# A change to a kernel

A Trainium2 kernel in raw Bass for eight cores. Each change is traced through the code before it is run; then its result is given, and at the end why.

## The inputs

From the reference program:

~~~python
kernel_name = 'mk_dlrm_tower_d1_rec_r8_9563c3'
~~~

The reference program's inputs, by name, type and shape, before any split over the cores:

~~~text
dense_ctx: float32 [2048, 16]
ids: int32 [2048, 39]
tbl_0: float32 [125000, 16]
tbl_1: float32 [125000, 16]
tbl_2: float32 [1250, 16]
tbl_3: float32 [12500, 16]
tbl_4: float32 [12500, 16]
tbl_5: float32 [12500, 16]
tbl_6: float32 [1000, 16]
tbl_7: float32 [125000, 16]
tbl_8: float32 [12500, 16]
tbl_9: float32 [125000, 16]
tbl_10: float32 [1250, 16]
tbl_11: float32 [1250, 16]
tbl_12: float32 [125000, 16]
tbl_13: float32 [1250, 16]
tbl_14: float32 [12500, 16]
tbl_15: float32 [125000, 16]
tbl_16: float32 [1000, 16]
tbl_17: float32 [125000, 16]
tbl_18: float32 [1250, 16]
tbl_19: float32 [125000, 16]
tbl_20: float32 [125000, 16]
tbl_21: float32 [1000, 16]
tbl_22: float32 [1250, 16]
tbl_23: float32 [12500, 16]
tbl_24: float32 [12500, 16]
tbl_25: float32 [1250, 16]
tbl_26: float32 [12500, 16]
tbl_27: float32 [1250, 16]
tbl_28: float32 [1250, 16]
tbl_29: float32 [1000, 16]
tbl_30: float32 [1250, 16]
tbl_31: float32 [125000, 16]
tbl_32: float32 [1250, 16]
tbl_33: float32 [12500, 16]
tbl_34: float32 [1250, 16]
tbl_35: float32 [1000, 16]
tbl_36: float32 [1250, 16]
tbl_37: float32 [1250, 16]
tbl_38: float32 [125000, 16]
W_top1: float32 [272, 512]
b_top1: float32 [512]
W_top2: float32 [512, 256]
b_top2: float32 [256]
W_top3: float32 [256, 1]
L0_rec_w0: float32 [39, 39, 128]
L0_rec_w1: float32 [39, 64, 128]
L0_rec_w2: float32 [39, 64, 128]
L0_rec_b0: float32 [128]
L0_rec_b1: float32 [128]
L0_rec_b2: float32 [128]
~~~

## The kernel

This version passes the check below.

~~~python
from collections import namedtuple
from contextlib import ExitStack
import concourse.bass as bass
from concourse import mybir
F32 = mybir.dt.float32
F32R = mybir.dt.float32r
I32 = mybir.dt.int32
ALU = mybir.AluOpType
ACT = mybir.ActivationFunctionType
AX_X = mybir.AxisListType.X
CORES = 8
P = 128
FIELDS = 39
D = 16
S = 128
HALF = S // 2
ROWS = 256
CHUNKS = 16
CHUNK_ROWS = [ROWS // CHUNKS] * CHUNKS
ROW0 = [sum(CHUNK_ROWS[:c]) for c in range(CHUNKS)]
RW = CHUNK_ROWS[0]
W = RW * D
JT = 3
T0 = 7
ROWS0 = JT * FIELDS
LAST0 = (JT - 1) * FIELDS
PARTS0 = [range(0, 4), range(4, T0)]
XROWS = 64
TK = 20
GT = 5
PARTS = TK // GT
SPLIT = [3, 2, 3, 2]
MAX_SPLIT = max(SPLIT)
SPLITS = sum(SPLIT)
WHOLES = TK - SPLITS
SPLIT_TILES = [(layer, part * GT + at) for layer in (1, 2) for part in range(PARTS) for at in range(SPLIT[part])]
WHOLE_TILES = [(layer, part * GT + at) for layer in (1, 2) for part in range(PARTS) for at in range(SPLIT[part], GT)]
PRODS = 5
HIGHS = 5
LOWS = 5
AHEAD = 3
FILLS = PARTS * GT // 2
SLOTS = AHEAD * PARTS
LAG = 2
STEP = P // RW
LOOKUPS = -(-FIELDS // STEP)
N_LOOKUPS = CHUNKS * LOOKUPS
LOOKUP0 = [c * LOOKUPS for c in range(CHUNKS)]
AGAIN = -(-(JT * T0 - 1) // STEP)
GATHER_FIRST = 3
GATHER_EACH = 16
WARM = 10
TOP_AT = 9
Group = namedtuple("Group", "layer chunk part")
def lookups(c):
    return [(f0, min(STEP, FIELDS - f0)) for f0 in range(0, FIELDS, STEP)]
SEL0 = STEP * LOOKUPS
SEL_W = HALF + FIELDS + SEL0
PICK_W = FIELDS + (JT - 1) * T0 + T0 - 1
PAIRED = HALF + FIELDS
SEL_PARTS = 7
def sequence():
    order = [Group(0, 0, part) for part in range(len(PARTS0))]
    for c in range(CHUNKS):
        order += [Group(1, c, part) for part in range(PARTS)]
        if c + 1 < CHUNKS:
            order += [Group(0, c + 1, part) for part in range(len(PARTS0))]
        if c:
            order += [Group(2, c - 1, part) for part in range(PARTS)]
    return order + [Group(2, CHUNKS - 1, part) for part in range(PARTS)]
GROUPS = sequence()
INDEX = {g: n for n, g in enumerate(GROUPS)}
def first_of(layer, c):
    return INDEX[Group(layer, c, 0)]
def last_of(layer, c):
    return INDEX[Group(layer, c, (len(PARTS0) if layer == 0 else PARTS) - 1)]
SUBS = [n for n, g in enumerate(GROUPS) if g.layer]
SUB_OF = {n: s for s, n in enumerate(SUBS)}
def subs_until(n):
    return sum(m <= n for m in SUBS)
def tiles_in(g):
    return len(PARTS0[g.part]) if g.layer == 0 else GT
def split_at(layer, part):
    return (layer - 1) * SPLITS + sum(SPLIT[:part])
def whole_at(layer, part):
    return (layer - 1) * WHOLES + sum(GT - many for many in SPLIT[:part])
def build(nc, dense_t_in, ids, table, w0_fwd, w0_swp, w12, small, wt1, wt2, out):
    H1 = wt1.shape[1]
    H2 = wt2.shape[1]
    M1, M2 = H1 // P, H2 // P
    ctx = ExitStack()
    with ctx:
        def sb(name, shape, dt=F32):
            return ctx.enter_context(nc.sbuf_tensor(name, shape, dt))
        def bank(name):
            return ctx.enter_context(nc.psum_tensor(name, [P, 512], F32))
        def sem(name):
            return ctx.enter_context(nc.semaphore(name))
        x0_rows = nc.dram_tensor("x0_rows", (CHUNKS * XROWS * W,), F32, kind="Internal")
        w0_sb = sb("w0_sb", [P, T0, S])
        w_whole = sb("w_whole", [P, 2 * WHOLES, S])
        w_high = sb("w_high", [P, 2 * SPLITS, S], F32R)
        w_low = sb("w_low", [P, 2 * SPLITS, S], F32R)
        ids_sb = sb("ids_sb", [P, 2, N_LOOKUPS], I32)
        rows_sb = sb("rows_sb", [P, N_LOOKUPS], I32)
        emb = sb("emb", [P, N_LOOKUPS, D])
        pair0 = sb("pair0", [P, 2, T0, W])
        x0_three = sb("x0_three", [P, 2, W])
        xh = sb("xh", [P, SLOTS, GT, W])
        prod = sb("prod", [P, PRODS, GT, W])
        high = sb("high", [P, HIGHS, MAX_SPLIT, W], F32R)
        low = sb("low", [P, LOWS, MAX_SPLIT, W], F32R)
        direct01 = sb("direct01", [P, 2, W])
        direct2 = sb("direct2", [P, 2, W])
        sum01 = sb("sum01", [P, ROWS])
        sum2 = sb("sum2", [P, ROWS])
        small_sb = sb("small_sb", [P, small.shape[1]])
        dense_t = sb("dense_t", [D, ROWS])
        wt1_sb = sb("wt1_sb", [P, 2, H1])
        wt1d_sb = sb("wt1d_sb", [D, H1])
        wt2_sb = sb("wt2_sb", [P, M1, H2])
        ident = sb("ident", [P, P])
        sel_sb = sb("sel_sb", [P, SEL_W + PICK_W + RW])
        x0_two = sb("x0_two", [PAIRED, W], F32R)
        h1 = pair0[:, 0, 0:M1, :]
        h2 = pair0[:, 0, M1:M1 + M2, :]
        y_sb = pair0[0:1, 1, 0, :]
        own_row = sel_sb[:, SEL_W + PICK_W:]
        bias_sb = small_sb[:, 0:3]
        bt1_sb = small_sb[:, 3:3 + M1]
        bt2_sb = small_sb[:, 3 + M1:3 + M1 + M2]
        wt3_sb = small_sb[:, 3 + M1 + M2:3 + M1 + 2 * M2].unsqueeze(2)
        PIECES = 2
        stage = [xh[:, 2 * PARTS + i].rearrange("p t w -> p (t w)")[:, 0:SPLITS * S]
                 .rearrange("p (t s) -> p t s", s=S) for i in range(PIECES)]
        placed = xh[:, PARTS]
        picks = low[0:PAIRED].rearrange("p s t w -> p (s t w)")
        pick_xh, pick_pair = picks[:, 0:TK * P], picks[:, TK * P:TK * P + (T0 + 1) * ROWS0]
        w0_swapped = prod[:, PRODS - 1].rearrange("p t w -> p (t w)")[:, 0:T0 * S].rearrange("p (t s) -> p t s", s=S)
        z0, z1, x0_ps, xk1 = bank("z0"), bank("z1"), bank("x0_ps"), bank("xk1")
        late = ctx.enter_context(nc.psum_tensor("z2_xk2", [P, 4 * 512], F32))
        z2 = [late[:, i * 512:(i + 1) * 512] for i in range(2)]
        xk2 = [late[:, i * 512:(i + 1) * 512] for i in range(2, 4)]
        fill_ps = [b[:, 0:2 * W] for b in (x0_ps, z1, xk1, z2[0], z2[1], xk2[0], xk2[1])]
        FILL_BANK = [0, 1, 2, 3, 4, 5, 6, 0, 3, 4]
        FIRST_FILLS = 3
        first_pairs = late[0:ROWS0, 0:T0 * W].rearrange("p (t w) -> p t w", w=W)
        h1_ps = [b[:, 0:ROWS] for b in (z0, z1, xk1, x0_ps)]
        h2_ps = [b[:, 0:ROWS] for b in xk2]
        y_ps = z0[0:1, ROWS:2 * ROWS]
        s_ids = [sem(f"ids_loaded{i}") for i in range(2)]
        s_rows = sem("table_rows_ready")
        s_w0 = sem("w0_loaded")
        s_stage = [sem(f"w_stage_loaded{i}") for i in range(PIECES)]
        s_whole = [sem(f"w_whole_loaded{layer}") for layer in (1, 2)]
        s_ident = sem("identity_made")
        s_selzero = sem("sel_zeroed")
        s_sel = sem("sel_made")
        s_pick = sem("pair_picks_ready")
        s_pickxh = sem("xh_picks_ready")
        s_gather0 = [sem(f"looked_up0_{n}") for n in range(LOOKUPS)]
        s_placed = sem("lookups_placed")
        s_x0col = sem("x0_columns")
        s_x0high = sem("x0_high_ready")
        s_x0low = sem("x0_low_ready")
        s_spread = sem("first_pairs_spread")
        s_three0 = sem("first_x0_three_ready")
        s_fillps = sem("xh_spread")
        s_fill = sem("xh_filled")
        s_small = sem("small_loaded")
        s_w0zero = sem("w0_zeroed")
        s_w0sum = sem("w0_summed")
        s_whigh = sem("w_high_ready")
        s_wlow = sem("w_low_ready")
        s_wzero = sem("w_whole_zeroed")
        s_gather = [sem(f"looked_up{c}") for c in range(CHUNKS)]
        s_x0 = [sem(f"x0_stored{i}") for i in range(2)]
        s_three = [sem(f"x0_three_loaded{i}") for i in range(2)]
        s_pair0 = [sem(f"pair0_loaded{i}") for i in range(2)]
        s_xh = [sem(f"xh_loaded{slot}") for slot in range(SLOTS)]
        s_x0ps = sem("x0_ps_ready")
        s_xk1 = sem("xk1_ready")
        s_xk2 = sem("xk2_ready")
        s_prod = sem("products_made")
        s_high = sem("highs_made")
        s_low = sem("lows_made")
        s_main = sem("groups_summed")
        s_lowsum = sem("lows_summed")
        s_z = [sem(f"z{layer}_read") for layer in range(3)]
        s_red01 = sem("direct01_reduced")
        s_red2 = sem("direct2_reduced")
        s_top = sem("top_weights_loaded")
        s_h1 = sem("h1_products")
        s_h1a = sem("h1_ready")
        s_h2 = sem("h2_products")
        s_h2a = sem("h2_ready")
        s_y = sem("y_products")
        s_ya = sem("y_ready")
        s_out = sem("out_stored")
        block = ctx.enter_context(nc.Block())
        def x0_at(c, field):
            return (c * XROWS + field) * W
        def xh_slot(c, part):
            return (c * PARTS + part) % SLOTS
        def xh_loads(c):
            return 2 * 16 * (c // AHEAD + (c % AHEAD > 0))
        def loads_of(c):
            return (c + 1) // 2
        def z_of(layer, c):
            return (z0, z1, z2[c % 2])[layer][:, 0:W]
        def prod_tiles(n):
            g = GROUPS[n]
            return prod[0:ROWS0 if g.layer == 0 else P, n % PRODS, 0:tiles_in(g), :]
        def prod_sub(s):
            many = SPLIT[GROUPS[SUBS[s]].part]
            return prod[:, SUBS[s] % PRODS, 0:many, :]
        def high_sub(s):
            return high[:, s % HIGHS, 0:SPLIT[GROUPS[SUBS[s]].part], :]
        def low_sub(s):
            return low[:, s % LOWS, 0:SPLIT[GROUPS[SUBS[s]].part], :]
        def piece(i):
            return slice(i * SPLITS, (i + 1) * SPLITS)
        @block.sync
        def _(sp):
            for i, some in enumerate((slice(0, LOOKUPS), slice(LOOKUPS, N_LOOKUPS))):
                sp.dma_start(ids_sb[:, :, some], ids[:, :, some]).then_inc(s_ids[i], 16)
            sp.dma_start(w0_sb[0:ROWS0], w0_fwd).then_inc(s_w0, 16)
            sp.dma_start(w0_swapped[0:ROWS0], w0_swp).then_inc(s_w0, 16)
            for n in range(LOOKUPS):
                sp.wait_ge(s_gather0[n], 16)
            def load_weights(i):
                sp.dma_start(stage[i], w12[:, piece(i), :]).then_inc(s_stage[i], 16)
                sp.dma_start(w_whole[:, i * WHOLES:(i + 1) * WHOLES, :],
                             w12[:, 2 * SPLITS + i * WHOLES:2 * SPLITS + (i + 1) * WHOLES, :]
                             ).then_inc(s_whole[i], 16)
            load_weights(0)
            def store_x0(c):
                sp.wait_ge(s_gather[c], 16 * LOOKUPS)
                full, used = LOOKUPS - 1, RW * lookups(c)[-1][1]
                for field, n0, n1, rows in ((0, 0, full, P), (0, full, LOOKUPS, used), (FIELDS, 0, AGAIN, P)):
                    sp.dma_start(bass.AP(x0_rows, x0_at(c, field) + n0 * P * D, [[D, rows], [P * D, n1 - n0], [1, D]]),
                                 emb[0:rows, LOOKUP0[c] + n0:LOOKUP0[c] + n1, :]).then_inc(s_x0[c % 2], 16)
            def wait_stored(c):
                sp.wait_ge(s_x0[c % 2], 16 * 3 * loads_of(c))
            def load_pair0(c):
                wait_stored(c)
                if c >= 2:
                    sp.wait_ge(s_prod, last_of(0, c - 2) + 1)
                    if c > 2:
                        sp.wait_ge(s_x0ps, c - 2)
                for j in range(JT):
                    sp.dma_start(x0_three[j * FIELDS:(j + 1) * FIELDS, c % 2, :],
                                 bass.AP(x0_rows, x0_at(c, 0), [[W, FIELDS], [1, W]])).then_inc(s_three[c % 2], 16)
                for j in range(JT):
                    sp.dma_start(pair0[j * FIELDS:(j + 1) * FIELDS, c % 2],
                                 bass.AP(x0_rows, x0_at(c, j * T0), [[W, FIELDS], [1, T0 * W]])
                                 ).then_inc(s_pair0[c % 2], 16)
            def load_xh(c, part):
                slot = xh_slot(c, part)
                for lo, field in ((0, 2 * part), (HALF, 2 * part + 1)):
                    sp.dma_start(xh[lo:lo + HALF, slot],
                                 bass.AP(x0_rows, x0_at(c, field * GT), [[0, HALF], [1, GT * W]])
                                 ).then_inc(s_xh[slot], 16)
            store_x0(1)
            load_weights(1)
            for c in range(1, AHEAD):
                load_pair0(c)
                store_x0(c + 1)
                sp.wait_ge(s_x0col, 1)
                if c == AHEAD - 1:
                    sp.wait_ge(s_wlow, PIECES)
                for part in range(PARTS):
                    load_xh(c, part)
            for c in range(3, CHUNKS):
                load_pair0(c)
                if c + 1 < CHUNKS:
                    store_x0(c + 1)
                for part in range(PARTS):
                    sp.wait_ge(s_prod, INDEX[Group(2, c - AHEAD, part)] + 1)
                    load_xh(c, part)
                if c == TOP_AT:
                    sp.dma_start(wt1_sb[:], wt1[0:2 * P, :].rearrange("(k p) m -> p k m", p=P)).then_inc(s_top, 16)
                    sp.dma_start(wt1d_sb[:], wt1[2 * P:2 * P + D, :]).then_inc(s_top, 16)
                    sp.dma_start(wt2_sb[:], wt2.rearrange("(k p) m -> p k m", p=P)).then_inc(s_top, 16)
            sp.wait_ge(s_ya, 1)
            sp.dma_start(out.rearrange("b o -> o b"), y_sb).then_inc(s_out, 16)
            sp.wait_ge(s_out, 16)
        @block.gpsimd
        def _(pool):
            def look_up(at):
                pool.indirect_dma_start(emb[:, at, :], None, table,
                                        bass.IndirectOffsetOnAxis(ap=rows_sb[:, at:at + 1], axis=0)
                                        ).then_inc(s_gather[at // LOOKUPS] if at >= LOOKUPS else s_gather0[at], 16)
            pool.memset(ident[:], 0.0).then_inc(s_ident, 1)
            pool.wait_ge(s_ident, 1)
            pool.affine_select(ident[:], ident[:], [[-1, P]], ALU.not_equal, 1.0, base=0, channel_multiplier=1
                               ).then_inc(s_ident, 1)
            for i, some in enumerate((slice(0, LOOKUPS), slice(LOOKUPS, N_LOOKUPS))):
                pool.wait_ge(s_ids[i], 16)
                pool.tensor_tensor(rows_sb[:, some], ids_sb[:, 0, some], ids_sb[:, 1, some], ALU.add).then_inc(s_rows, 1)
                pool.wait_ge(s_rows, i + 1)
                for n in range(some.start, min(some.stop, GATHER_FIRST * LOOKUPS)):
                    look_up(n)
            at = GATHER_FIRST * LOOKUPS
            for s in range(len(SUBS)):
                pool.wait_ge(s_high, s + 1)
                if s == 0:
                    pool.wait_ge(s_fillps, FILLS)
                if s >= LOWS:
                    pool.wait_ge(s_lowsum, s - LOWS + 1)
                pool.tensor_tensor(low_sub(s), prod_sub(s), high_sub(s).bitcast(F32), ALU.subtract).then_inc(s_low, 1)
                if at < N_LOOKUPS and (s < GATHER_EACH or s % (2 * PARTS) < LOOKUPS):
                    look_up(at)
                    at += 1
        @block.scalar
        def _(act):
            act.wait_ge(s_ids[0], 16)
            act.dma_start(small_sb[:], small).then_inc(s_small, 16)
            act.dma_start(dense_t[:], dense_t_in).then_inc(s_small, 16)
            act.wait_ge(s_sel, SEL_PARTS)
            def pick_from(first, pattern):
                return bass.AP(sel_sb, SEL_W + first, [[SEL_W + PICK_W + RW, PAIRED]] + pattern)
            act.activation(pick_pair[:, 0:ROWS0].rearrange("p (j f) -> p j f", f=FIELDS),
                           pick_from(0, [[0, JT], [1, FIELDS]]), ACT.Copy).then_inc(s_pick, 1)
            act.activation(pick_pair[:, ROWS0:].rearrange("p (t j f) -> p t j f", j=JT, f=FIELDS),
                           pick_from(0, [[1, T0], [T0, JT], [1, FIELDS]]), ACT.Copy).then_inc(s_pick, 1)
            for part in range(PARTS):
                act.activation(pick_xh[:, part * GT * P:(part + 1) * GT * P]
                               .rearrange("p (t h k) -> p t h k", h=2, k=HALF),
                               pick_from(2 * part * GT, [[1, GT], [GT, 2], [0, HALF]]), ACT.Copy).then_inc(s_pickxh, 1)
            def fill(i):
                act.wait_ge(s_fillps, i + 1)
                act.activation(xh[:, 0:PARTS].rearrange("p s t w -> p (s t w)")[:, 2 * i * W:2 * (i + 1) * W],
                               fill_ps[FILL_BANK[i]], ACT.Copy).then_inc(s_fill, 1)
            def split_weights(i):
                act.wait_ge(s_stage[i], 16)
                act.activation(w_high[:, piece(i), :], stage[i], ACT.Copy).then_inc(s_whigh, 1)
            act.wait_ge(s_x0col, 1)
            act.activation(x0_two[:], z1[0:PAIRED, 0:W], ACT.Copy).then_inc(s_x0high, 1)
            act.wait_ge(s_spread, 1)
            act.activation(x0_three[0:ROWS0, 0, :], x0_ps[0:ROWS0, 0:W], ACT.Copy).then_inc(s_three0, 1)
            for i in range(FIRST_FILLS):
                fill(i)
            split_weights(0)
            act.wait_ge(s_small, 2 * 16)
            def relu(dst, layer, c, lo, hi):
                return act.activation(dst, z_of(layer, c)[lo:hi], ACT.Relu, bias=bias_sb[lo:hi, layer:layer + 1])
            def copy_x0(c):
                act.wait_ge(s_three[c % 2], 16 * JT * loads_of(c))
                act.wait_ge(s_prod, last_of(0, c - 1) + 1)
                if c == 1:
                    act.wait_ge(s_fill, FILLS)
                act.activation(x0_ps[0:ROWS0, 0:W], x0_three[0:ROWS0, c % 2, :], ACT.Copy).then_inc(s_x0ps, 1)
            def activate0(c):
                act.wait_ge(s_main, last_of(0, c) + 1)
                if c == 0:
                    act.wait_ge(s_fill, FIRST_FILLS)
                else:
                    act.wait_ge(s_prod, last_of(1, c - 1) + 1)
                relu(xk1[0:HALF, 0:W], 0, c, 0, HALF)
                relu(xk1[HALF:S, 0:W], 0, c, 0, HALF).then_inc(s_xk1, 1)
                if c >= 2:
                    act.wait_ge(s_red01, c - 1)
                relu(direct01[0:HALF, c % 2, :], 0, c, HALF, S).then_inc(s_z[0], 1)
            def activate1(c):
                act.wait_ge(s_lowsum, subs_until(last_of(1, c)))
                if c >= 2:
                    act.wait_ge(s_prod, last_of(2, c - 2) + 1)
                relu(xk2[c % 2][0:HALF, 0:W], 1, c, 0, HALF)
                relu(xk2[c % 2][HALF:S, 0:W], 1, c, 0, HALF).then_inc(s_xk2, 1)
                relu(direct01[HALF:S, c % 2, :], 1, c, HALF, S).then_inc(s_z[1], 1)
            def activate2(c):
                act.wait_ge(s_lowsum, subs_until(last_of(2, c)))
                if c >= 2:
                    act.wait_ge(s_red2, c - 1)
                relu(direct2[:, c % 2, :], 2, c, 0, S).then_inc(s_z[2], 1)
            for n, g in enumerate(GROUPS):
                if g.layer:
                    s = SUB_OF[n]
                    act.wait_ge(s_prod, n + 1)
                    if s >= HIGHS:
                        act.wait_ge(s_main, SUBS[s - HIGHS] + 1)
                        act.wait_ge(s_low, s - HIGHS + 1)
                    act.activation(high_sub(s), prod_sub(s), ACT.Copy).then_inc(s_high, 1)
                for c in range(CHUNKS):
                    if c and n == first_of(0, c) - (3 if c > 1 else 1):
                        copy_x0(c)
                    if n == min(last_of(0, c) + LAG, first_of(1, c) - 1):
                        activate0(c)
                        if c == 0:
                            for i in range(FIRST_FILLS, FILLS):
                                fill(i)
                    if c == 0 and n == last_of(1, 0):
                        split_weights(1)
                    if n == min(last_of(1, c) + LAG + 2, first_of(2, c) - 1):
                        activate1(c)
                    if n == min(last_of(2, c) + LAG + 2, len(GROUPS) - 1):
                        activate2(c)
            for m in range(M1):
                act.wait_ge(s_h1, m + 1)
                act.activation(h1[:, m, :], h1_ps[m], ACT.Relu, bias=bt1_sb[:, m:m + 1]).then_inc(s_h1a, 1)
            for m in range(M2):
                act.wait_ge(s_h2, m + 1)
                act.activation(h2[:, m, :], h2_ps[m], ACT.Relu, bias=bt2_sb[:, m:m + 1]).then_inc(s_h2a, 1)
            act.wait_ge(s_y, 1)
            act.activation(y_sb, y_ps, ACT.Copy).then_inc(s_ya, 1)
        @block.vector
        def _(dve):
            def place(n):
                rows = P if n < LOOKUPS - 1 else RW * lookups(0)[-1][1]
                dve.wait_ge(s_gather0[n], 16)
                dve.tensor_tensor(placed[0:rows, n, :].rearrange("p (b d) -> p b d", d=D),
                                  emb[0:rows, n, :].unsqueeze(1).broadcast_to([rows, RW, D]),
                                  own_row[0:rows].unsqueeze(2).broadcast_to([rows, RW, D]), ALU.mult
                                  ).then_inc(s_placed, 1)
            def low_weights(i):
                dve.wait_ge(s_whigh, i + 1)
                dve.tensor_tensor(w_low[:, piece(i), :], stage[i], w_high[:, piece(i), :].bitcast(F32),
                                  ALU.subtract).then_inc(s_wlow, 1)
                dve.wait_ge(s_whole[i], 16)
                dve.memset(w_whole[HALF:P, (i + 1) * WHOLES - 1, :], 0.0).then_inc(s_wzero, 1)
            dve.memset(sel_sb[:], 0.0).then_inc(s_selzero, 1)
            dve.wait_ge(s_selzero, 1)
            dve.wait_ge(s_ident, 2)
            for dst, groups in ((own_row, "p (g b) -> p b g"), (sel_sb[:, SEL0:SEL0 + STEP], "p (g b) -> p g b"),
                                (sel_sb[:, SEL0 + HALF:SEL0 + HALF + STEP], "p (g b) -> p g b")):
                dve.tensor_reduce(dst, ident[:].rearrange(groups, b=RW), AX_X, ALU.add).then_inc(s_sel, 1)
            for lo, hi in ((0, HALF), (HALF, PAIRED)):
                for at in range(0, PICK_W, FIELDS):
                    many = min(FIELDS, PICK_W - at)
                    dve.tensor_copy(sel_sb[lo:hi, SEL_W + at:SEL_W + at + many], ident[lo:hi, lo:lo + many]
                                    ).then_inc(s_sel, 1)
            dve.wait_ge(s_sel, SEL_PARTS)
            for n in range(LOOKUPS):
                place(n)
            dve.wait_ge(s_x0high, 1)
            dve.tensor_tensor(x0_two[HALF:PAIRED], z1[HALF:PAIRED, 0:W], x0_two[HALF:PAIRED].bitcast(F32),
                              ALU.subtract).then_inc(s_x0low, 1)
            dve.wait_ge(s_w0, 32)
            dve.memset(w0_swapped[0:FIELDS, 0, :], 0.0).then_inc(s_w0zero, 1)
            dve.wait_ge(s_w0zero, 1)
            dve.tensor_tensor(w0_sb[0:ROWS0], w0_sb[0:ROWS0], w0_swapped[0:ROWS0], ALU.add).then_inc(s_w0sum, 1)
            dve.wait_ge(s_w0sum, 1)
            def multiply(n):
                g = GROUPS[n]
                many = tiles_in(g)
                if g.layer == 0 and g.chunk == 0:
                    dve.wait_ge(s_spread, 2 + g.part)
                    dve.wait_ge(s_three0, 1)
                    tiles = PARTS0[g.part]
                    rows, one = ROWS0, first_pairs[:, tiles[0]:tiles[0] + many, :]
                    other = x0_three[0:ROWS0, 0, :]
                elif g.layer == 0:
                    dve.wait_ge(s_pair0[g.chunk % 2], 16 * JT * loads_of(g.chunk))
                    dve.wait_ge(s_x0ps, g.chunk)
                    tiles = PARTS0[g.part]
                    rows, one = ROWS0, pair0[0:ROWS0, g.chunk % 2, tiles[0]:tiles[0] + many, :]
                    other = x0_ps[0:ROWS0, 0:W]
                else:
                    slot = xh_slot(g.chunk, g.part)
                    rows, one = P, xh[:, slot]
                    if g.chunk:
                        dve.wait_ge(s_xh[slot], xh_loads(g.chunk))
                    else:
                        dve.wait_ge(s_fill, -(-GT * (g.part + 1) // 2))
                    dve.wait_ge((None, s_xk1, s_xk2)[g.layer], g.chunk + 1)
                    other = (None, xk1, xk2[g.chunk % 2])[g.layer][:, 0:W]
                if n >= PRODS:
                    dve.wait_ge(s_main, n - PRODS + 1)
                    if subs_until(n - PRODS):
                        dve.wait_ge(s_low, subs_until(n - PRODS))
                dve.tensor_tensor(prod_tiles(n), one, other.unsqueeze(1).broadcast_to([rows, many, W]),
                                  ALU.mult).then_inc(s_prod, 1)
            def reduce01(c):
                dve.wait_ge(s_z[0], c + 1)
                dve.wait_ge(s_z[1], c + 1)
                dve.tensor_reduce(sum01[:, ROW0[c]:ROW0[c] + RW],
                                  direct01[:, c % 2, :].rearrange("s (b d) -> s b d", d=D), AX_X, ALU.add
                                  ).then_inc(s_red01, 1)
            def reduce2(c):
                dve.wait_ge(s_z[2], c + 1)
                dve.tensor_reduce(sum2[:, ROW0[c]:ROW0[c] + RW],
                                  direct2[:, c % 2, :].rearrange("s (b d) -> s b d", d=D), AX_X, ALU.add
                                  ).then_inc(s_red2, 1)
            for n in range(len(GROUPS)):
                multiply(n)
                if n == last_of(0, 0):
                    low_weights(0)
                if n == last_of(1, 0):
                    low_weights(1)
                for c in range(CHUNKS):
                    if n == min(last_of(1, c) + LAG + 5, len(GROUPS) - 1):
                        reduce01(c)
                    if n == min(last_of(2, c) + LAG + 5, len(GROUPS) - 1):
                        reduce2(c)
        @block.tensor
        def _(pe):
            def sum_main(n):
                g = GROUPS[n]
                acc = z_of(g.layer, g.chunk)
                first = g.part == 0
                free = g.chunk - 1 if g.layer == 2 else g.chunk
                if first and free > 0:
                    pe.wait_ge(s_z[g.layer], free)
                pe.wait_ge(s_prod, n + 1)
                if g.layer == 0:
                    for at, t in enumerate(PARTS0[g.part]):
                        rows = LAST0 if t == T0 - 1 else ROWS0
                        mm = pe.matmul(acc, w0_sb[0:rows, t, :], prod_tiles(n)[0:rows, at, :],
                                       start=first, stop=t == T0 - 1)
                        first = False
                    mm.then_inc(s_main, 1)
                    return
                many = GT - SPLIT[g.part]
                if g.chunk == 0 and first:
                    pe.wait_ge(s_wzero, g.layer)
                    pe.wait_ge(s_wlow, g.layer)
                for at in range(many):
                    pe.matmul(acc, w_whole[:, whole_at(g.layer, g.part) + at, :],
                              prod_tiles(n)[:, SPLIT[g.part] + at, :], start=first, stop=False)
                    first = False
                s = SUB_OF[n]
                pe.wait_ge(s_high, s + 1)
                for at in range(SPLIT[g.part]):
                    for w in (w_high, w_low):
                        mm = pe.matmul(acc, w[:, split_at(g.layer, g.part) + at, :], high_sub(s)[:, at, :],
                                       start=False, stop=False)
                mm.then_inc(s_main, 1)
            def sum_lows(n):
                g = GROUPS[n]
                if g.layer == 0:
                    return
                s = SUB_OF[n]
                pe.wait_ge(s_low, s + 1)
                for at in range(SPLIT[g.part]):
                    mm = pe.matmul(z_of(g.layer, g.chunk), w_high[:, split_at(g.layer, g.part) + at, :],
                                   low_sub(s)[:, at, :], start=False,
                                   stop=g.part == PARTS - 1 and at == SPLIT[g.part] - 1)
                mm.then_inc(s_lowsum, 1)
            def mlp_dense():
                pe.wait_ge(s_small, 2 * 16)
                pe.wait_ge(s_top, 3 * 16)
                pe.wait_ge(s_z[0], CHUNKS)
                pe.wait_ge(s_z[1], CHUNKS)
                for m in range(M1):
                    pe.matmul(h1_ps[m], wt1d_sb[:, m * P:(m + 1) * P], dense_t[:], start=True, stop=False)
            def spread(dst, picked):
                return pe.matmul(dst, picked, x0_two[:], start=True, stop=True)
            def fill(i):
                for at in range(2):
                    t = 2 * i + at
                    mm = spread(fill_ps[FILL_BANK[i]][:, at * W:(at + 1) * W], pick_xh[:, t * P:(t + 1) * P])
                mm.then_inc(s_fillps, 1)
            pe.wait_ge(s_pick, 2)
            pe.wait_ge(s_sel, SEL_PARTS)
            for _ in range(WARM):
                pe.matmul(xk1[0:ROWS0], pick_pair[:, 0:ROWS0], pick_pair[:, 0:512], start=True, stop=True)
            for n in range(LOOKUPS):
                pe.wait_ge(s_placed, n + 1)
                rows = P if n < LOOKUPS - 1 else RW * lookups(0)[-1][1]
                mm = pe.matmul(z1[0:PAIRED, 0:W], sel_sb[0:rows, SEL0 - n * STEP:SEL0 - n * STEP + PAIRED],
                               placed[0:rows, n, :], start=n == 0, stop=n == LOOKUPS - 1)
            mm.then_inc(s_x0col, 1)
            pe.wait_ge(s_x0low, 1)
            spread(x0_ps[0:ROWS0, 0:W], pick_pair[:, 0:ROWS0]).then_inc(s_spread, 1)
            for tiles in PARTS0:
                for t in tiles:
                    mm = spread(first_pairs[:, t, :], pick_pair[:, (t + 1) * ROWS0:(t + 2) * ROWS0])
                mm.then_inc(s_spread, 1)
            pe.wait_ge(s_pickxh, PARTS)
            for i in range(FIRST_FILLS):
                if FILL_BANK[i] == 0:
                    pe.wait_ge(s_three0, 1)
                fill(i)
            pe.wait_ge(s_w0sum, 1)
            for part in range(len(PARTS0)):
                sum_main(part)
                for i in range(FIRST_FILLS + 2 * part, FIRST_FILLS + 2 * (part + 1)):
                    fill(i)
            for i in range(FIRST_FILLS + 2 * len(PARTS0), FILLS):
                pe.wait_ge(s_fill, FILL_BANK.index(FILL_BANK[i]) + 1)
                fill(i)
            for n, g in enumerate(GROUPS):
                if n == first_of(2, CHUNKS - 1):
                    for late in range(n - LAG, n):
                        sum_lows(late)
                    mlp_dense()
                if n > last_of(0, 0):
                    sum_main(n)
                if n >= LAG and not first_of(2, CHUNKS - 1) <= n < first_of(2, CHUNKS - 1) + LAG:
                    sum_lows(n - LAG)
            for late in range(len(GROUPS) - LAG, len(GROUPS)):
                sum_lows(late)
            pe.wait_ge(s_red01, CHUNKS)
            for m in range(M1):
                pe.matmul(h1_ps[m], wt1_sb[:, 0, m * P:(m + 1) * P], sum01[:], start=False, stop=False)
            pe.wait_ge(s_red2, CHUNKS)
            for m in range(M1):
                cols = slice(m * P, (m + 1) * P)
                pe.matmul(h1_ps[m], wt1_sb[:, 1, cols], sum2[:], start=False, stop=True).then_inc(s_h1, 1)
            for m in range(M2):
                for k in range(M1):
                    pe.wait_ge(s_h1a, k + 1)
                    mm = pe.matmul(h2_ps[m], wt2_sb[:, k, m * P:(m + 1) * P], h1[:, k, :],
                                   start=k == 0, stop=k == M1 - 1)
                mm.then_inc(s_h2, 1)
            for k in range(M2):
                pe.wait_ge(s_h2a, k + 1)
                mm = pe.matmul(y_ps, wt3_sb[:, k, :], h2[:, k, :], start=k == 0, stop=k == M2 - 1)
            mm.then_inc(s_y, 1)
def kernel(**inputs):
    import numpy as np
    import concourse.bacc as bacc
    from concourse.bass_utils import run_bass_kernel_spmd
    inputs = {name: np.ascontiguousarray(a) for name, a in inputs.items()}
    tables = [inputs[f"tbl_{f}"] for f in range(FIELDS)]
    starts = np.cumsum([0] + [t.shape[0] for t in tables[:-1]])
    batch_row = np.zeros((P, N_LOOKUPS), np.int64)
    field = np.zeros((P, N_LOOKUPS), np.int64)
    for c in range(CHUNKS):
        for n, (f0, many) in enumerate(lookups(c)):
            p = np.arange(P) % (CHUNK_ROWS[c] * many)
            batch_row[:, LOOKUP0[c] + n] = ROW0[c] + p % CHUNK_ROWS[c]
            field[:, LOOKUP0[c] + n] = f0 + p // CHUNK_ROWS[c]
    i = np.arange(ROWS0)
    t = np.arange(T0)
    here = np.broadcast_to((i % FIELDS)[:, None], (ROWS0, T0))
    there = (here + T0 * (i // FIELDS)[:, None] + t[None, :]) % FIELDS
    w0 = inputs["L0_rec_w0"]
    h = 2 * GT * (np.arange(TK) // GT) + np.arange(TK) % GT + GT * (np.arange(P) // HALF)[:, None]
    tile_row = np.minimum(h, FIELDS - 1) * HALF + np.arange(P)[:, None] % HALF
    tiles = {layer: inputs[f"L0_rec_w{layer}"].reshape(FIELDS * HALF, S)[tile_row] for layer in (1, 2)}
    w12 = np.stack([tiles[layer][:, t] for layer, t in SPLIT_TILES + WHOLE_TILES], axis=1)
    offsets = starts[field].astype(inputs["ids"].dtype)
    shared = {
        "table": np.concatenate(tables, axis=0),
        "w0_fwd": np.ascontiguousarray(w0[here, there]),
        "w0_swp": np.ascontiguousarray(w0[there, here]),
        "w12": np.ascontiguousarray(w12),
        "small": np.ascontiguousarray(np.concatenate([inputs[name].reshape(-1, P) for name in (
            "L0_rec_b0", "L0_rec_b1", "L0_rec_b2", "b_top1", "b_top2", "W_top3")]).T),
        **{name: inputs[name] for name in ("W_top1", "W_top2")},
    }
    maps = []
    for core in range(CORES):
        own = slice(core * ROWS, (core + 1) * ROWS)
        maps.append({"dense_t": np.ascontiguousarray(inputs["dense_ctx"][own].T),
                     "ids": np.stack([inputs["ids"][own][batch_row, field], offsets], axis=1), **shared})
    nc = bacc.Bacc("TRN2", target_bir_lowering=False, num_devices=CORES)
    aps = [nc.dram_tensor(f"in_{name}_dram", a.shape, mybir.dt.from_np(a.dtype), kind="ExternalInput").ap()
           for name, a in maps[0].items()]
    out = nc.dram_tensor("out_0_dram", (ROWS, 1), F32, kind="ExternalOutput").ap()
    build(nc, *aps, out)
    r = run_bass_kernel_spmd(nc, [{f"in_{name}_dram": a for name, a in m.items()} for m in maps],
                             core_ids=list(range(CORES)))
    return np.concatenate([r.results[core]["out_0_dram"] for core in range(CORES)], axis=0)
~~~

## The check

Each version is built for the chip and then run in the instruction-level simulator with its race detector on. The run must end, and the outputs must be finite and agree with the reference within bounds. A version can fail by a data race, a semaphore race, a deadlock, NaN or inf, wrong values, a read of memory that it has not written, or a refusal by the build. The simulator fills memory that was never written with NaN and refuses most reads of bytes that still belong to an earlier tile.

## Change 1, to the kernel above

~~~diff
--- before.py
+++ after.py
@@ -47,9 +47,10 @@
 N_LOOKUPS = CHUNKS * LOOKUPS
 LOOKUP0 = [c * LOOKUPS for c in range(CHUNKS)]
 AGAIN = -(-(JT * T0 - 1) // STEP)
-GATHER_FIRST = 3
+GATHER_FIRST = 18
 GATHER_EACH = 16
-WARM = 10
+WARM = 24
+BRIDGE = 10
 TOP_AT = 9
 Group = namedtuple("Group", "layer chunk part")
 def lookups(c):
@@ -63,10 +64,11 @@
     order = [Group(0, 0, part) for part in range(len(PARTS0))]
     for c in range(CHUNKS):
         order += [Group(1, c, part) for part in range(PARTS)]
-        if c + 1 < CHUNKS:
-            order += [Group(0, c + 1, part) for part in range(len(PARTS0))]
-        if c:
-            order += [Group(2, c - 1, part) for part in range(PARTS)]
+        after = [Group(0, c + 1, part) for part in range(len(PARTS0))] if c + 1 < CHUNKS else []
+        if c == 1:
+            order += [Group(2, 0, part) for part in range(2)] + after + [Group(2, 0, part) for part in range(2, PARTS)]
+        else:
+            order += after + [Group(2, c - 1, part) for part in range(PARTS if c else 0)]
     return order + [Group(2, CHUNKS - 1, part) for part in range(PARTS)]
 GROUPS = sequence()
 INDEX = {g: n for n, g in enumerate(GROUPS)}
@@ -226,14 +228,14 @@
                 sp.dma_start(ids_sb[:, :, some], ids[:, :, some]).then_inc(s_ids[i], 16)
             sp.dma_start(w0_sb[0:ROWS0], w0_fwd).then_inc(s_w0, 16)
             sp.dma_start(w0_swapped[0:ROWS0], w0_swp).then_inc(s_w0, 16)
-            for n in range(LOOKUPS):
-                sp.wait_ge(s_gather0[n], 16)
             def load_weights(i):
                 sp.dma_start(stage[i], w12[:, piece(i), :]).then_inc(s_stage[i], 16)
                 sp.dma_start(w_whole[:, i * WHOLES:(i + 1) * WHOLES, :],
                              w12[:, 2 * SPLITS + i * WHOLES:2 * SPLITS + (i + 1) * WHOLES, :]
                              ).then_inc(s_whole[i], 16)
-            load_weights(0)
+            sp.wait_ge(s_gather0[1], 16)
+            for i in range(PIECES):
+                load_weights(i)
             def store_x0(c):
                 sp.wait_ge(s_gather[c], 16 * LOOKUPS)
                 full, used = LOOKUPS - 1, RW * lookups(c)[-1][1]
@@ -262,14 +264,14 @@
                                  bass.AP(x0_rows, x0_at(c, field * GT), [[0, HALF], [1, GT * W]])
                                  ).then_inc(s_xh[slot], 16)
             store_x0(1)
-            load_weights(1)
             for c in range(1, AHEAD):
                 load_pair0(c)
-                store_x0(c + 1)
                 sp.wait_ge(s_x0col, 1)
                 if c == AHEAD - 1:
                     sp.wait_ge(s_wlow, PIECES)
                 for part in range(PARTS):
+                    if part == PARTS // 2:
+                        store_x0(c + 1)
                     load_xh(c, part)
             for c in range(3, CHUNKS):
                 load_pair0(c)
@@ -299,9 +301,9 @@
                 pool.wait_ge(s_ids[i], 16)
                 pool.tensor_tensor(rows_sb[:, some], ids_sb[:, 0, some], ids_sb[:, 1, some], ALU.add).then_inc(s_rows, 1)
                 pool.wait_ge(s_rows, i + 1)
-                for n in range(some.start, min(some.stop, GATHER_FIRST * LOOKUPS)):
+                for n in range(some.start, min(some.stop, GATHER_FIRST)):
                     look_up(n)
-            at = GATHER_FIRST * LOOKUPS
+            at = GATHER_FIRST
             for s in range(len(SUBS)):
                 pool.wait_ge(s_high, s + 1)
                 if s == 0:
@@ -551,10 +553,11 @@
                     t = 2 * i + at
                     mm = spread(fill_ps[FILL_BANK[i]][:, at * W:(at + 1) * W], pick_xh[:, t * P:(t + 1) * P])
                 mm.then_inc(s_fillps, 1)
+            pe.wait_ge(s_ident, 2)
+            for _ in range(WARM):
+                pe.matmul(xk1[:, 0:P], ident[:], ident[:], start=True, stop=True)
             pe.wait_ge(s_pick, 2)
             pe.wait_ge(s_sel, SEL_PARTS)
-            for _ in range(WARM):
-                pe.matmul(xk1[0:ROWS0], pick_pair[:, 0:ROWS0], pick_pair[:, 0:512], start=True, stop=True)
             for n in range(LOOKUPS):
                 pe.wait_ge(s_placed, n + 1)
                 rows = P if n < LOOKUPS - 1 else RW * lookups(0)[-1][1]
@@ -580,6 +583,8 @@
             for i in range(FIRST_FILLS + 2 * len(PARTS0), FILLS):
                 pe.wait_ge(s_fill, FILL_BANK.index(FILL_BANK[i]) + 1)
                 fill(i)
+            for _ in range(BRIDGE):
+                pe.matmul(xk2[1][0:ROWS0], pick_pair[:, 0:ROWS0], pick_pair[:, 0:512], start=True, stop=True)
             for n, g in enumerate(GROUPS):
                 if n == first_of(2, CHUNKS - 1):
                     for late in range(n - LAG, n):
~~~

### Trace

1. The hunks in order.
 - Constants: GATHER_FIRST 3 (chunks) becomes 18 (lookups), WARM 10 becomes 24, and BRIDGE = 10 is new.
 - `sequence()`: at c == 1 two Group(2,0,·) now stand before Group(0,2,·) and two after.
 - SP start: the five `s_gather0` waits shrink to `s_gather0[1]`, and both weight pieces load there (stage = xh slots 8 and 9, w_whole, s_stage, s_whole).
 - SP loop: `store_x0(c + 1)` moves between parts 1 and 2 of load_xh.
 - Pool: the lookup ranges use GATHER_FIRST directly.
 - PE: the warm matmuls read `ident` into `xk1[:, 0:P]` and wait `s_ident` 2.
 - PE: ten bridge matmuls write `xk2[1][0:ROWS0]` from `pick_pair`, after the last fill.

2. Lookups. STEP = 128/16 = 8, LOOKUPS = 5, N_LOOKUPS = 80. The first slice gives min(5,18), lookups 0..4. The second gives 5..17, and `at` starts at 18, so no lookup is skipped or doubled. Of the remaining 62, sixteen go at s = 0..15, then five in every eight s. SUBS has 128 entries, so all 80 are issued. Each chunk's semaphore still gets 5 × 16. This closes.

3. New group order. The indices are L0c0 0-1, L1c0 2-5, L0c1 6-7, L1c1 8-11, L2c0 12-13, L0c2 14-15, L2c0 16-17, L1c2 18-21, L0c3 22-23, L2c1 24-27. Does any wait look forward?
 - activate1(0) sits at min(9, 11) = 9 on ScalarE and needs s_lowsum 4. PE runs sum_lows(5) at n = 7. Product 12 needs s_xk2 1, so it comes after that.
 - copy_x0(2) sits at n = 11 and needs s_prod 8.
 - activate1(1) sits at min(15, 23) = 15 and needs s_lowsum 8, reached by sum_lows(11) at n = 13. sum_main(13) needs product 13 and high s = 9, both issued before n = 15 on ScalarE.
 - activate0(2) sits at min(17, 17) = 17. It needs s_main 16, s_prod 12 and s_red01 1; reduce01(0) runs at n = 12 on VectorE. High s = 11 needs s_main 11 and s_low 7, both earlier.
 - load_xh(3, part) waits s_prod 13, 14, 17 and 18. Those products read xh slots 0..3, already filled, and L0c2 needs pair0(2), loaded earlier.
 No cycle appears. The z2[0] sum, paused for group 14 and 15 in z0, lies in another bank, so no `start` in z0 clears it. The order closes.

4. SP start. Were the removed gather waits protecting anything? `placed` is xh slot 4 and the stages are slots 8 and 9, so nothing overlaps; `place` has its own `dve.wait_ge(s_gather0[n], 16)`. Stage 1 is written early. Its next writer is load_xh(2, ·), behind `sp.wait_ge(s_wlow, PIECES)`, which is after split_weights(1) and low_weights(1). w_whole piece 1 is disjoint from piece 0 and waited for by `s_whole[1]`. Closed.

5. Moved store. store_x0(3) waits s_gather[3] for lookups 15..19. Lookups 18 and 19 go out after Pool's s = 0 and 1, which need only L1c0 and its on-chip fills, not a chunk 2 load. load_pair0(3) still waits for the stores through wait_stored(3). load_xh(c) relies on wait_stored(c), done in load_pair0(c) before. No deadlock.

6. Warm matmuls. `ident` is finished at s_ident 2, and nothing writes it afterwards. Both operands are fp32, 128 by 128, into 128 columns of one bank. xk1 is next written by fill 2, also on PE, and first read by ScalarE after s_fillps 3. Per the Trainium skill's TensorE page, matmuls start and complete in program order. Closed.

7. Bridge, PSUM side. The bank is xk2[1], which is entry 6 of `fill_ps`. FILL_BANK is [0,1,2,3,4,5,6,0,3,4], so fill 6 spreads 2 × 256 = 512 columns over the whole of xk2[1], and ScalarE copies it out with `act.wait_ge(s_fillps, i + 1)` and then `s_fill`. Has PE waited for that copy before the bridge overwrites rows 0..116, columns 0..511?

8. The PE waits on s_fill come from `pe.wait_ge(s_fill, FILL_BANK.index(FILL_BANK[i]) + 1)`. For i = 7: bank 0, first index 0, value 1. For i = 8: bank 3, index 3, value 4. For i = 9: bank 4, index 4, value 5. So PE knows only that fills 0..4 were read. ScalarE takes them in order, so fills 5 (xk2[0]) and 6 (xk2[1]) may still be pending. The bridge loop has no wait at all.

9. Can some other wait cover fill 6? Before the bridge PE waits s_prod 1 and 2 in sum_main(0) and sum_main(1); those products do not depend on the fills. No other PE wait reaches s_fill 7. On ScalarE, fill(5) and fill(6) follow fill(4), while PE after s_fill 5 issues only fill 9's two matmuls and then the bridge. A PE write and a ScalarE read of the same bytes in the same bank are unordered. The timing is also tight: two matmuls stand against two ScalarE copies of 512 columns. The Trainium skill's PSUM page also makes a PE write against a ScalarE read in one bank × quadrant a collision, with wrong data read.

10. Bridge, SBUF side. `pick_pair[:, 0:512]` lives in `low` at columns 2560..3071. One `low` slot is 3 × 256 = 768 columns, so slot 3 is 2304..3071. Pool's low_sub(3) writes SPLIT[3] = 2 tiles, 2304..2815, overlapping 2560..2815 on partitions 0..102. Pool's guard is `pool.wait_ge(s_fillps, FILLS)`, which fires at fill 9, before the bridge. s = 3 further needs s_high 4, product 5, s_main 1 and s_fill 10. None is incremented after the bridge. This is a second unordered pair, though with more slack in time.

11. Later users of xk2[1]: activate1(1) writes it only after s_lowsum 8, behind the bridge in PE order. The first_pairs tile 6 in that bank was read by product 1, which sum_main(1) waited for. Those two close.

12. Ranking. Reordering, lookups, SP moves and warm-up hold. The bridge overwrites fill 6's bank with only s_fill 5 known, while ScalarE still has that bank to read; this is met first. The race on `low` stands behind it. The race detector is expected to stop the run with a data race on xk2[1] between PE and ScalarE.

Verdict before the run: it fails with a data race (chance of passing: 4 in 100).

### Result

The version failed with a data race.

~~~text
PsumBankConflict: PSUM bank conflict (core 0): PE WRITE(z2_xk2) and the earlier Activation READ(z2_xk2) both use PSUM bank 7, partitions 0-31, and nothing orders them: the earlier instruction is Activation instruction #21 and engine PE is only synchronized with Activation instructions through #19.
Prior Instruction I-1104 : ACT Activation wait:S[xh_spread]>=7 out=[dt.float32@xh_set+3072:[[15360, 128], [1, 512]]] in=[dt.float32@z2_xk2_set+1536:[[2048, 128], [1, 512]], 0, 1, 0] func=ActivationFunctionType.Copy  update:S[xh_filled]++1
Current Instruction I-2877 :  PE Matmult out=[dt.float32@z2_xk2_set+1536:[[2048, 117], [1, 512]]] in=[dt.float32r@low_set+2560:[[3840, 103], [1, 512]], dt.float32r@low_set+2560:[[3840, 103], [1, 117]]] start_tensor_calc=True stop_tensor_calc=True tile_size=(128, 128) tile_position=(0, 0) 
~~~

## Trying a fix

Steps 8 and 9 found this fault: the message's Activation READ is fill 6, the one behind `xh_spread` >= 7, in PSUM bank 7 (`xk2[1]`), and PE is synchronized only through #19. A repair that keeps the bridge on `xk2[1]` can supply `s_fill` 7 before the bridge. Step 10's overlap in `low` needs mending too.

~~~diff
--- before.py
+++ after.py
@@ -584,6 +584,7 @@
                 pe.wait_ge(s_fill, FILL_BANK.index(FILL_BANK[i]) + 1)
                 fill(i)
+            pe.wait_ge(s_fill, FILL_BANK.index(6) + 1)
             for _ in range(BRIDGE):
-                pe.matmul(xk2[1][0:ROWS0], pick_pair[:, 0:ROWS0], pick_pair[:, 0:512], start=True, stop=True)
+                pe.matmul(xk2[1][0:ROWS0], pick_pair[:, W:W + ROWS0], pick_pair[:, W:W + 512], start=True, stop=True)
             for n, g in enumerate(GROUPS):
                 if n == first_of(2, CHUNKS - 1):
~~~

`FILL_BANK.index(6) + 1` is 7, so ScalarE's copy of fill 6 precedes the bridge; PE has issued that fill and both layer 0 sums, so no cycle forms. The operands now span columns 2816 to 3327 of `low`, all written before `s_pick` 2. `low_sub(3)` stops at 2815, `low_sub(4)` follows product 8 and `s_main` 4, `low_sub(8)` follows `s_lowsum` 4. The remaining risk is a fault in the reordered groups that the early stop hid. Chance of passing: 88 in 100.

The patched version passed the check.

The run confirms that the added wait and the shifted operands satisfy the check; the version was not run on a chip. The wait cures the reported fault. It gives up any overlap of the bridge with ScalarE's copies of fills 5 and 6. Writing the bridge into `z1` would need no new wait, since `s_fill` 5 already covers that bank's copy. The wait was not run without the operand shift, so the need for the shift rests on the count in step 10, not on a run.

## Why change 1 failed

The rule that decides the case is in the message: two engines that use one PSUM bank on the same partitions (per 32-partition quadrant) need something that orders them, and a wait on ScalarE's semaphore orders PE only behind the instructions up to the one that raised it to that value.

Before the change no filler matmul stood between fill 6 and the later uses of `xk2[1]`. The next writer was ScalarE itself, in `activate1(1)`, and PE's own next write came only with the top layers.

The result on a chip could be wrong: the Trainium skill's PSUM page says a TensorE write against a ScalarE read in one bank × quadrant at once collides, and the reader mostly gets wrong data. How often they would overlap was not measured.

The trace in hindsight. The forecast before the run was right. Steps 7 to 9 decided it.

One slip, in step 3: "both issued before n = 15 on ScalarE". Product 13 is issued by VectorE; only high s = 9 is ScalarE's. The no-cycle finding stands. Another is in step 2: "Each chunk's semaphore still gets 5 × 16" holds for chunks 1 to 15; chunk 0's five lookups each add 16 to their own `s_gather0[n]`. The lookup count stands.

Step 10's second pair, the bridge's read of `low` columns 2560..2815 against `low_sub(3)`, recounts correctly and was not reported. The patched version does not have it, since its operands begin at column 2816. The passing run settles for the simulator the doubts on group order, lookups, early weight loads and warm-up.

To carry over. When filler matmuls are added to keep TensorE busy, take the bank they write, find the last read or write of it by another engine in the same quadrants, and check that the semaphore value PE has already waited for covers that access. Then check that later users of the bank, and later writers of the operands, on other engines wait for something that PE signals after the filler.
